# A change to a kernel

A Trainium2 kernel in raw Bass. Each change is traced through the code before it is run; then its result is given, and at the end why.

## The inputs

From the reference program:

~~~python
kernel_name = 'mk_conv_attn_hybrid_d2_conv_nhwc384_r4_0fae6f'
~~~

The reference program's inputs, by name, type and shape:

~~~text
x: float32 [8, 32, 32, 96]
L0_conv_qkv_w: float32 [96, 288]
L0_conv_qkv_b: float32 [288]
L0_conv_proj_w: float32 [96, 96]
L0_conv_proj_b: float32 [96]
L0_conv_rel_pos_h: float32 [63, 16]
L0_conv_rel_pos_w: float32 [63, 16]
L1_attn_w_attn: float32 [96, 288]
L1_attn_w_proj: float32 [96, 96]
L1_ffn_gate_w: float32 [96, 4]
L1_ffn_gate_b: float32 [4]
L1_ffn_w1: float32 [4, 96, 384]
L1_ffn_b1: float32 [4, 384]
L1_ffn_w2: float32 [4, 384, 96]
L1_ffn_b2: float32 [4, 96]
~~~

## The kernel

This version passes the check below. Parts that the changes do not touch are left out, as marked.

~~~python
from contextlib import ExitStack
import concourse.bass as bass
from concourse import mybir
F32 = mybir.dt.float32
F32R = mybir.dt.float32r
BF16 = mybir.dt.bfloat16
ALU = mybir.AluOpType
ACT = mybir.ActivationFunctionType
AX = mybir.AxisListType.X
B, HS, WS, C = 8, 32, 32, 96
T = HS * WS
NH, HD = 6, 16
P = 128
NT = T // P
HALF = 512
NC = T // HALF
PAIRS = NH // 2
NE, HID = 4, 384
HJ = HID // P
GROUP = C // 32
SCALE = HD ** -0.5
BIG = 1.0e30
WIN = 2 * HS - 1
GN_EPS, LN_EPS, GATE_EPS = 1e-5, 1e-5, 1e-9
REL_STEP = 4
REL_FILLS = HS // REL_STEP
ATT_FILLS = NH * NT
Q_SLOTS = (0, 0, 1, 1, 0, 2)
K_SLOTS = (0, 1, 0, 1, 2, 0)
C_ID, C_GRP, C_TIE, C_S1, C_S2, C_END = 0, 128, 224, 240, 241, 242
STAGES = ("p_gn", "p_qkv0", "gn", "attn1", "p_rel", "lead", "turn", "attn0", "qkv0", "attn0b", "norm", "mix")
LEAD = 8
def max_cols(layer, t, kc):
    return max(0, min(HALF, (t + 1) * P - kc * HALF)) if layer else HALF
def max_steps(layer, heads):
    return [(h, t, kc) for h in heads for t in range(NT) for kc in range(NC) if max_cols(layer, t, kc)]
MAX_STEPS = {"attn0": max_steps(0, range(2, NH)), "attn1": max_steps(1, range(2, NH)), "lead": max_steps(0, range(2))}
PER_PAIR = [len(MAX_STEPS[s]) // (PAIRS - 1) for s in ("attn0", "attn1")]
LEAD_EARLY = 8
MAXES = [("max", i) for i in range(2 * NT)]
MIX = ([("val0", 0), ("val0", 1)] + [("rel", g) for g in range(6)]
# ... lines 42 to 48 left out
    if stage in ("p_gn", "p_qkv0", "p_rel"):
        return kind == "first"
    if stage in ("gn", "qkv0", "rel"):
        return kind in ("first", "second", "body")
    if stage in ("attn1", "turn", "norm", "a"):
        return kind != "first"
    return kind != "last"
def parts(kind):
    return [p for p in ("rel", "a", "next_mix") if there(p, kind)]
def part_of(what):
    return "a" if what[0] in ("up", "down", "back", "gate") else "rel" if what[0] in ("rel", "val0") else "next_mix"
def steps(stage, kind):
    return [x for x in MIX if part_of(x) in parts(kind)]
def fills(stage, kind):
    return [x for x in steps(stage, kind) if x[0] in ("up", "rel", "max", "res", "tr", "qk", "val", "val0")]
def by_act(what):
    return what[0] in ("up", "tr", "val", "val0")
_ATT = {"attn0": 1, "attn1": 1}
_PROJ = {"norm": 1, "next_mix": 1}
_DEN = {"turn": 1, "next_mix": 1}
_GN = {"p_gn": 1, "gn": 1}
_QKV0 = {"p_qkv0": 1, "qkv0": 1}
_LEVELS = {"p_qkv0": 2, "qkv0": 2, "next_mix": 2}
_NORMS = {**_GN, **_PROJ}
INCS = {
    "xt_in": {"gn": 16}, "x0_in": {"attn0": 16}, "out_done": {"a": 16},
    "gstat": _GN, "xnt_gn": _GN,
    "var_ready": _NORMS, "ln_var": _NORMS, "rs0": _NORMS,
    "t_full": {"p_qkv0": 4, "attn1": ATT_FILLS, "p_rel": REL_FILLS, "attn0": 2 * NT, "qkv0": 2,
               "attn0b": ATT_FILLS - 2 * NT, "rel": REL_FILLS + 2, "a": NE * HJ, "next_mix": 6 + 2 * NT},
    "s_full": {**{s: len(m) for s, m in MAX_STEPS.items()}, "norm": 4, "a": 2 * NE},
    "m_full": {"attn1": PAIRS, "lead": 1, "attn0": PAIRS - 1, "a": 1},
    "gsum_full": _GN, "gsum_free": _GN,
# ... lines 82 to 99 left out
for _r in "tsmy":
    INCS[f"{_r}_free"] = dict(INCS[f"{_r}_full"])
INCS["ta_free"] = {"p_qkv0": 2, "rel": 2, "a": NE * HJ, "next_mix": 3}
INCS["t_free"] |= {"p_qkv0": 2, "rel": REL_FILLS, "a": 0, "next_mix": 3 + 2 * NT}
START = 2
def kind_of(it):
    if it is None:
        return "first"
    return "body" if not isinstance(it, int) else {0: "second", B - 2: "pre"}.get(it, "last")
def incs(sem, stage, kind):
    table = INCS[sem]
    if stage == "mix":
        return sum(table.get(p, 0) for p in parts(kind))
    return table.get(stage, 0) if there(stage, kind) else 0
def before(sem, stage, kind):
    return sum(incs(sem, s, kind) for s in STAGES[:STAGES.index(stage)])
def total(sem, kind):
    return before(sem, "mix", kind) + incs(sem, "mix", kind)
PER = {s: total(s, "body") for s in INCS}
def upto(sem, it, stage, n):
    kind = kind_of(it)
    here = START + before(sem, stage, kind) + n
    if it is None:
        return here
    here += total(sem, "first")
    if kind == "second":
        return here
    if kind == "last":
        return here + total(sem, "second") + (B - 3) * PER[sem] + total(sem, "pre")
    return it * PER[sem] + (total(sem, "second") - PER[sem] + here)
def att_t(layer, n):
    return ("attn0b", n - 2 * NT) if layer == 0 and n >= 2 * NT else (f"attn{layer}", n)
def att_m(layer, p):
    return ("attn1", p) if layer else ("attn0", p - 1) if p else ("lead", 0)
def next_layer0(it):
    return kind_of(it) in ("first", "second", "body")
def next_lead(it):
    return kind_of(it) != "last"
def t_slot(stage, n):
    return n % 2
def s_bank(stage, n):
    return n % 2
def q_from(layer, kt):
    return kt * P if layer else 0
def build(nc, x_tok, x_t, consts, hots, masks, w_qkv0, b_qkv0, w_p0, b_p0, rel_h, rel_w, w_qkv1, w_p1, gate_w, gate_b,
          w1, b1, w2, b2, out):
    with ExitStack() as ctx:
        def sb(name, shape, dt=F32):
            return ctx.enter_context(nc.sbuf_tensor(name, shape, dt))
        def ps(name, shape):
            return ctx.enter_context(nc.psum_tensor(name, shape, F32))
        sems = {n: ctx.enter_context(nc.semaphore(n)) for n in INCS}
# ... lines 152 to 159 left out
        t_full = sems["t_full"]
# ... lines 161 to 166 left out
        lvl3 = sems["lvl3"]
# ... lines 168 to 170 left out
        spill_q = sems["spill_q"]
        spill_k = sems["spill_k"]
        qr_in = sems["qr_in"]
        ab_in = sems["ab_in"]
# ... lines 175 to 188 left out
        gate_max_ready = sems["gate_max_ready"]
        gate_exp_ready = sems["gate_exp_ready"]
        dve_chain = sems["dve_chain"]
        t_free = sems["t_free"]
        s_free = sems["s_free"]
        m_free = sems["m_free"]
        y_free = sems["y_free"]
        const_in = ctx.enter_context(nc.semaphore("const_in"))
        setup = ctx.enter_context(nc.semaphore("setup"))
        first_x = ctx.enter_context(nc.semaphore("first_x"))
# ... lines 199 to 201 left out
        ident_b = sb("ident_b", [P, P], BF16)
        mask_q = sb("mask_q", [P, P], BF16)
        mask_k = sb("mask_k", [P, P], BF16)
# ... lines 205 to 221 left out
        split = sb("split", [C, 2, 3, T], BF16)
        resid = sb("resid", [C, T])
        qr = sb("qr", [C + 1, NH, T], BF16)
        kr = sb("kr", [C + 1, NH, T], BF16)
        qa = sb("qa", [P, NH, T], BF16)
        ka = sb("ka", [P, NH, T], BF16)
        qb = sb("qb", [C + 1, NH, T], F32R)
        kb = sb("kb", [C + 1, NH, T], F32R)
# ... lines 230 to 254 left out
        psT = ps("psT", [P, 2, T])
# ... lines 256 to 258 left out
        scr = nc.dram_tensor("scr", [C, 2, 3, T], BF16).ap()
        scr32 = nc.dram_tensor("scr32", [C, 4, T], F32).ap()
        scr_d = scr.rearrange("(h d) s l t -> d s l h t", d=HD)
        scr1 = nc.dram_tensor("scr1", [C, 2, 3, T], BF16).ap()
# ... lines 263 to 276 left out
        def _(sp):
# ... lines 278 to 281 left out
            def fill_slots(dst, src_d, s, slots, heads, done):
                for n, l in enumerate(slots):
                    sp.dma_start(dst[n * HD:(n + 1) * HD, heads, :], src_d[:, s, l, heads]).then_inc(done, 16)
            def gather(it, layer, p):
                sp.wait_ge(o_free, upto("o_free", it, f"attn{layer}", p + 1))
                for hh in range(2):
                    for c in range(NC):
                        h, j = 2 * p + hh, 32 * (2 * hh + c)
                        rows, cols = slice(h * HD, (h + 1) * HD), slice(c * HALF, (c + 1) * HALF)
                        sp.dma_start(au[rows, cols], ot[j:j + HD, p, :]).then_inc(au_in, 16)
                        sp.dma_start(lb[rows, cols], ot[j + HD:j + 2 * HD, p, :]).then_inc(au_in, 16)
            def spill_q0(it, st):
                sp.wait_ge(lvl3, upto("lvl3", it, st, 1))
                sp.dma_start(scr[:, 0], split[:, 0]).then_inc(spill_q, 16)
                sp.wait_ge(wide3, upto("wide3", it, st, 1))
                sp.dma_start(scr32[:, 0:2], qb_raw[0:C, 0:2, :]).then_inc(spill_q, 16)
                sp.wait_ge(lvl3, upto("lvl3", it, st, 2))
                sp.dma_start(scr[:, 1], split[:, 1]).then_inc(spill_k, 16)
                sp.wait_ge(spill_q, upto("spill_q", it, st, 32))
                fill_slots(qr, scr_d, 0, Q_SLOTS, slice(0, NH), qr_in)
            def spill_k0(it, st):
                sp.wait_ge(wide3, upto("wide3", it, st, 2))
                sp.dma_start(scr32[:, 2:4], qb_raw[0:C, 2:4, :]).then_inc(spill_k, 16)
                sp.wait_ge(spill_k, upto("spill_k", it, st, 32))
            def operands0(heads):
                fill_slots(qa, scr_d, 0, Q_SLOTS[:4], heads, ab_in)
                fill_slots(ka, scr_d, 1, K_SLOTS[:4], heads, ab_in)
                for n in range(2):
                    rows = slice(64 + n * HD, 64 + (n + 1) * HD)
                    sp.dma_start(qb_raw[rows, heads, :], scr32_d[:, n, heads]).then_inc(ab_in, 16)
                    sp.dma_start(kb_raw[rows, heads, :], scr32_d[:, 3 - n, heads]).then_inc(ab_in, 16)
            def slots1(it):
                sp.wait_ge(lvl3, upto("lvl3", it, "mix", 1))
# ... lines 315 to 323 left out
            def load_x(row):
                sp.dma_start(xg[0:C, :], x_t[row]).then_inc(xt_in, 16)
            def attention1(it):
                if next_layer0(it):
                    load_x(it + 2)
                for p in range(PAIRS):
                    gather(it, 1, p)
            def attention0(it, row):
                sp.wait_ge(t_free, upto("t_free", it, "attn0", 0))
                sp.dma_start(x0[:, :, :], x_tok[row]).then_inc(x0_in, 16)
                gather(it, 0, 0)
                if next_layer0(it):
                    spill_q0(it, "qkv0")
                gather(it, 0, 1)
                if next_layer0(it):
                    spill_k0(it, "qkv0")
                    operands0(slice(0, 4))
                gather(it, 0, 2)
                if next_layer0(it):
                    operands0(slice(4, NH))
                slots1(it)
            def store(it, row):
                sp.wait_ge(y_free, upto("y_free", it, "mix", NE))
                sp.dma_start(out[row], x2[:, :, :]).then_inc(out_done, 16)
            sp.wait_ge(setup, n_setup)
            sp.dma_start(xg[0:C, :], x_t[0]).then_inc(first_x, 16)
            sp.wait_ge(ta_free, upto("ta_free", None, "p_qkv0", 2))
            load_x(1)
            spill_q0(None, "p_qkv0")
            spill_k0(None, "p_qkv0")
            operands0(slice(0, 4))
            operands0(slice(4, NH))
            attention0(None, 0)
# ... lines 357 to 371 left out
        def _(pe):
            mm = nc.tensor.matmul
            def take_t(it, stage, n):
                pe.wait_ge(t_free, upto("t_free", it, stage, n - 1))
                return psT[:, t_slot(stage, n), :]
# ... lines 377 to 386 left out
            def qk(layer, o, s):
                k, w, x = C + 1 - layer, wqkv[layer], (xg, xnt)[layer]
                for c in range(NC):
                    last = mm(o[0:C, c * HALF:(c + 1) * HALF], w[0:k, s * C:(s + 1) * C],
                              x[0:k, c * HALF:(c + 1) * HALF], start=True, stop=True)
                last.then_inc(t_full, 1)
            def val(layer, o, half):
                k, w, x = C + 1 - layer, wqkv[layer], (xg, xnt)[layer]
                for i in range(4):
                    t = 4 * half + i
                    last = mm(o[:, i * C:(i + 1) * C], x[0:k, t * P:(t + 1) * P], w[0:k, 2 * C:3 * C],
                              start=True, stop=True)
                last.then_inc(t_full, 1)
# ... lines 400 to 409 left out
            def max_scores(it, st, fill):
                h, t, kc = MAX_STEPS[st][fill]
                layer = 1 if st == "attn1" else 0
                n = max_cols(layer, t, kc)
                pe.wait_ge(s_free, upto("s_free", it, st, fill - 1))
                bank = psS[:, s_bank(st, fill), :]
                q, k, rows = ((qa, ka, P), (qr, kr, C))[layer]
                diagonal = layer == 1 and (t + 1) * P <= (kc + 1) * HALF
                last = mm(bank[:, 0:n], q[0:rows, h, t * P:(t + 1) * P], k[0:rows, h, kc * HALF:kc * HALF + n],
                          start=True, stop=not diagonal)
                if diagonal:
                    last = mm(bank[:, n - P:n], ident_b[:, :], mask_q[:, :], start=False, stop=True)
                last.then_inc(s_full, 1)
            def transpose_max(it, layer, p):
                ms, n = att_m(layer, p)
                if layer == 1 and p == 0:
                    pe.wait_ge(t_free, upto("t_free", it, ms, 0))
                else:
                    pe.wait_ge(rowmax, upto("rowmax", it, ms, p if layer else n + 1))
                pe.wait_ge(m_free, upto("m_free", it, ms, n))
                mm(psM[0:2 * NT, 0:P], mrow[:, p % 2, :], ident, is_transpose=True, start=True,
                   stop=True).then_inc(m_full, 1)
            def attention(it, layer):
                st, v = f"attn{layer}", vs[layer]
                def scores(p, kt, hh):
                    h, q0, ks = 2 * p + hh, q_from(layer, kt), slice(kt * P, (kt + 1) * P)
                    o = take_t(it, *att_t(layer, (p * NT + kt) * 2 + hh))
                    for c in range(NC):
                        a, b = max(q0, c * HALF), (c + 1) * HALF
                        if a >= b:
                            continue
                        if layer == 0:
                            mm(o[:, a:b], ka[:, h, ks], qa[:, h, a:b], start=True, stop=False)
                            last = mm(o[:, a:b], kb[:, h, ks], qb[:, h, a:b], start=False, stop=True)
                        else:
                            last = mm(o[:, a:b], kr[:, h, ks], qr[:, h, a:b], start=True, stop=a != q0)
                            if a == q0:
                                last = mm(o[:, a:a + P], ident_b[:, :], mask_k[:, :], start=False, stop=True)
                    last.then_inc(t_full, 1)
                def values(p, kt):
                    q0 = q_from(layer, kt)
                    if kt == 0:
                        pe.wait_ge(o_free, upto("o_free", it, st, p))
                    for hh in range(2):
                        ts, n = att_t(layer, (p * NT + kt) * 2 + hh)
                        pe.wait_ge(t_free, upto("t_free", it, ts, n + 1))
                        for c in range(NC):
                            a, j = max(q0, c * HALF), 32 * (2 * hh + c)
                            if a >= (c + 1) * HALF:
                                continue
                            end = NT if layer == 0 else (c + 1) * HALF // P
                            last = mm(psO[j:j + 2 * HD, a - c * HALF:HALF], v[:, kt, 2 * p + hh, :],
                                      probs[:, (2 * kt + hh) % 4, a:(c + 1) * HALF], start=kt == 0, stop=kt == end - 1)
                        last.then_inc(p_used, 1)
                n = PER_PAIR[layer]
                lead = layer == 1 and next_lead(it)
                if layer == 1:
                    pe.wait_ge(y_free, upto("y_free", it, st, 0))
                    transpose_max(it, 1, 0)
                    pe.wait_ge(l1_in, upto("l1_in", it, "attn1", 0))
                    for fill in range(LEAD):
                        max_scores(it, st, fill)
                for p in range(PAIRS):
                    next_q = layer == 0 and p == 1 and next_layer0(it)
                    skip = LEAD if layer == 1 and p == 0 or next_q else 0
                    ahead = [(st, f) for f in range(p * n + skip, (p + 1) * n)] if p + 1 < PAIRS else []
                    if lead and p:
                        early = range(LEAD_EARLY) if p == 1 else range(LEAD_EARLY, len(MAX_STEPS["lead"]))
                        ahead += [("lead", f) for f in early]
                    cut = [min(len(ahead), len(ahead) * i // (2 * NT - 4)) for i in range(2 * NT + 1)]
                    if next_q:
                        next_qkv(it, "qkv0", n)
                    if layer == 0:
                        pe.wait_ge(negmax_in, upto("negmax_in", it, st, 16 * p))
                    else:
                        pe.wait_ge(negmax_in, upto("negmax_in", it, st, 16 * (p + 1)))
                    for kt in range(NT):
                        for hh in range(2):
                            scores(p, kt, hh)
                            if hh == 1 and kt >= 1:
                                values(p, kt - 1)
                            for stage, fill in ahead[cut[2 * kt + hh]:cut[2 * kt + hh + 1]]:
                                if stage == "lead" and fill == 0:
                                    pe.wait_ge(ab_in, upto("ab_in", it, "lead", 0))
                                max_scores(it, stage, fill)
                        if kt == 1 and layer == 1 and p == 1 and next_layer0(it):
                            group_means(it, "gn")
                        if kt == NT - 2 and p + 1 < PAIRS:
                            transpose_max(it, layer, p + 1)
# ... lines 499 to 538 left out
            def gate_scores(it):
                pe.wait_ge(s_free, upto("s_free", it, "mix", 0))
                pe.wait_ge(m_free, upto("m_free", it, "mix", 0))
                for t in range(NT):
                    last = mm(psM[:, t * NE:(t + 1) * NE], xf[:, t * P:(t + 1) * P], gw[:, :], start=True, stop=True)
                last.then_inc(m_full, 1)
# ... lines 545 to 622 left out
            def group_means(it, st):
                pe.wait_ge(gstat, upto("gstat", it, st, 1))
                mm(psM[0:C, 256:258], group, gst[:, :], start=True, stop=True).then_inc(gsum_full, 1)
            def next_qkv(it, st, first=None):
                def maxima(a, b):
                    for fill in range(first + a, first + b) if first is not None else ():
                        max_scores(it, "attn0", fill)
                pe.wait_ge(xnt_gn, upto("xnt_gn", it, "gn" if st == "qkv0" else "p_gn", 1))
                qk(0, take_t(it, st, 0), 0)
                maxima(0, 2)
                qk(0, take_t(it, st, 1), 1)
                maxima(2, LEAD)
                if st == "p_qkv0":
                    for b in range(2):
                        val(0, take_t(it, st, 2 + b), b)
                    pe.wait_ge(ta_free, upto("ta_free", it, st, 2))
# ... lines 639 to 677 left out
        def _(act):
            A = nc.scalar.activation
            def rstd_guess(it, stage, v, lnv, y):
                act.wait_ge(var_ready, upto("var_ready", it, stage, 1))
                A(lnv, v, ACT.Ln).then_inc(ln_var, 1)
                act.wait_ge(ln_var, upto("ln_var", it, stage, 1))
                A(y, lnv, ACT.Exp, scale=-0.5).then_inc(rs0, 1)
            def exp_table():
                nc.scalar.preload_act_table_set("natural_log_exp_and_others")
            def levels_a(it, stage, layer, s):
                n = s if layer == 0 else fills(stage, kind_of(it)).index(("qk", s))
                if s == 0:
                    act.wait_ge(spill_q, upto("spill_q", it, stage, 0))
                    act.wait_ge(spill_k, upto("spill_k", it, stage, 0))
                act.wait_ge(t_full, upto("t_full", it, stage, n + 1))
                A(split[:, s, 0, :], psT[0:C, t_slot(stage, n), :], ACT.Copy, scale=(1.0, SCALE)[s]).then_inc(lvl1, 1)
            def keep_values(it, stage, layer, b):
                n = 2 + b if stage == "p_qkv0" else fills(stage, kind_of(it)).index(("val" if layer else "val0", b))
                act.wait_ge(t_full, upto("t_full", it, stage, n + 1))
                A(vs[layer][:, 4 * b:4 * b + 4, :, 0:HD],
                  psT[:, t_slot(stage, n), 0:4 * C].rearrange("p (t h d) -> p t h d", t=4, h=NH),
                  ACT.Copy).then_inc(ta_free, 1)
            def levels_b(it, stage, layer, s):
                freed = s + 1
                if layer == 1:
                    fs = fills(stage, kind_of(it))
                    freed = len([f for f in fs[:fs.index(("qk", s)) + 1] if not by_act(f)])
                act.wait_ge(t_free, upto("t_free", it, stage, freed))
                A(split[:, s, 1, :], res_of[s][0:C, :], ACT.Copy).then_inc(lvl2, 1)
            def levels_c(it, stage, s):
                act.wait_ge(lvl1, upto("lvl1", it, stage, s + 1))
                A(wide[:, 2 * s, :], split[:, s, 0, :], ACT.Copy)
                act.wait_ge(lvl3, upto("lvl3", it, stage, s + 1))
                A(wide[:, 2 * s + 1, :], split[:, s, 2, :], ACT.Copy).then_inc(wide3, 1)
            def neg_max(it, layer, p):
                ms, n = att_m(layer, p)
                act.wait_ge(m_full, upto("m_full", it, ms, n + 1))
                act.wait_ge(negmax_in, upto("negmax_in", it, ms, 16 * max(p - 1, 0) if layer else 0))
                A(negm[layer][:, p % 2, :], psM[0:2 * NT, 0:P], ACT.Copy, scale=-1.0).then_inc(m_free, 1)
                act.wait_ge(m_free, upto("m_free", it, ms, n + 1))
                row = (qb_raw, qr)[layer][C:C + 1, 2 * p:2 * p + 2, :]
                act.dma_start(row.rearrange("o h (t q) -> o (h t) q", q=P),
                              negm_raw[layer][:, p % 2, :]).then_inc(negmax_in, 16)
            def attention(it, layer):
                st = f"attn{layer}"
                def evacuate(p):
                    if layer == 0 and p == 0 and it is not None:
                        act.wait_ge(att_ready, upto("att_ready", it, "attn0", 0))
                    act.wait_ge(p_used, upto("p_used", it, st, 2 * NT * (p + 1)))
                    act.wait_ge(au_in, upto("au_in", it, st, 0))
                    A(ot[:, p, :], psO, ACT.Copy).then_inc(o_free, 1)
                if layer == 1:
                    neg_max(it, 1, 0)
                    exp_table()
                for p in range(PAIRS):
                    next_q = layer == 0 and next_layer0(it)
                    if next_q and p == 1:
                        for s in range(2):
                            levels_a(it, "qkv0", 0, s)
                    for kt in range(NT):
                        for hh in range(2):
                            n = (p * NT + kt) * 2 + hh
                            ts, m = att_t(layer, n)
                            act.wait_ge(t_full, upto("t_full", it, ts, m + 1))
                            act.wait_ge(p_used, upto("p_used", it, st, max(n - 3, 0)))
                            q0 = q_from(layer, kt)
                            A(probs[:, n % 4, q0:T], psT[:, t_slot(ts, m), q0:T], ACT.Exp).then_inc(t_free, 1)
                        if kt == 0 and p >= 1:
                            evacuate(p - 1)
                        if kt == NT - 2 and p + 1 < PAIRS:
                            neg_max(it, layer, p + 1)
                        elif kt == NT - 2 and layer == 1 and next_lead(it):
                            neg_max(it, 0, 0)
                        if kt == 1 and p == 1 and layer == 1 and next_layer0(it):
                            rstd_guess(it, "gn", gm[:, 3:4], gm[:, 4:5], gm[:, 5:6])
                        if kt == 2 and p == 0 and layer == 0 and it is not None:
                            den(it, "turn")
                        if layer == 0 and p == PAIRS - 1 and it is not None and kt == 2:
                            rstd_guess(it, "norm", sm[:, 5, :], sm[:, 6, :], sm[:, 7, :])
                        if next_q and p == 1 and kt in (0, 1):
                            levels_b(it, "qkv0", 0, kt)
                        if next_q and p == 1 and kt == 3:
                            levels_c(it, "qkv0", 0)
                        if next_q and p == 2 and kt == 1:
                            levels_c(it, "qkv0", 1)
                evacuate(PAIRS - 1)
            def den(it, stage):
                act.wait_ge(au_in, upto("au_in", it, stage, 0))
                act.wait_ge(lvl3, upto("lvl3", it, stage, 0))
                A(il[:, :], lb[:, :], ACT.Ln).then_inc(lnl, 1)
                act.wait_ge(lnl, upto("lnl", it, stage, 1))
                A(il[:, :], il[:, :], ACT.Exp, scale=-1.0).then_inc(il0, 1)
            def rel(it, stage, g, fill):
                if g == 0:
                    act.wait_ge(spill_q, upto("spill_q", it, stage, 0))
                    act.wait_ge(spill_k, upto("spill_k", it, stage, 0))
                act.wait_ge(t_full, upto("t_full", it, stage, fill + 1))
                rows, cols = rel_views(qa, 64, g, psT[:, t_slot(stage, fill), :])
                A(rows[0], rows[1], ACT.Copy).then_inc(rel_lead, 1)
                A(cols[0], cols[1], ACT.Copy).then_inc(rel_lead, 1)
            def tr(it, stage, layer):
                n = fills(stage, kind_of(it)).index(("tr", layer))
                act.wait_ge(t_full, upto("t_full", it, stage, n + 1))
                A(xnt[0:C, :], psT[0:C, t_slot(stage, n), :], ACT.Copy).then_inc(ta_free, 1)
# ... lines 782 to 859 left out
            def level3(it, stage):
                for s in range(1 if stage == "mix" else 2):
                    pool.wait_ge(lvl2, upto("lvl2", it, stage, s + 1))
                    nc.gpsimd.tensor_tensor(split[:, s, 2, :], res_of[s][0:C, :], split[:, s, 1, :],
                                            ALU.subtract).then_inc(lvl3, 1)
            def den(it):
                g = nc.gpsimd
                pool.wait_ge(il0, upto("il0", it, "turn", 1))
                g.tensor_tensor(lb[:, :], lb[:, :], il[:, :], ALU.mult).then_inc(pool_chain, 1)
                pool.wait_ge(pool_chain, upto("pool_chain", it, "turn", 1))
                g.tensor_tensor(lb[:, :], lb[:, :], il[:, :], ALU.mult).then_inc(pool_chain, 1)
                g.tensor_tensor(att[0:C, :], il[:, :], il[:, :], ALU.add).then_inc(pool_chain, 1)
                pool.wait_ge(pool_chain, upto("pool_chain", it, "turn", 3))
                g.tensor_tensor(il[:, :], att[0:C, :], lb[:, :], ALU.subtract).then_inc(pool_chain, 1)
                pool.wait_ge(pool_chain, upto("pool_chain", it, "turn", 4))
                g.tensor_tensor(att[0:C, :], il[:, :], au[:, :], ALU.mult).then_inc(att_ready, 1)
# ... lines 876 to 889 left out
        def _(dve):
            V = nc.vector
            done = [0]
            def ready(ins):
                done[0] += 1
                ins.then_inc(setup, 1)
                dve.wait_ge(setup, done[0])
# ... lines 897 to 920 left out
            def link(it, stage, ins):
                key = (kind_of(it), stage)
                count[key] = count.get(key, 0) + 1
                ins.then_inc(dve_chain, 1)
                dve.wait_ge(dve_chain, upto("dve_chain", it, stage, count[key]))
            def newton(it, stage, v, y, tmp, out):
                dve.wait_ge(rs0, upto("rs0", it, stage, 1))
                link(it, stage, V.tensor_tensor(tmp, y, y, ALU.mult))
                link(it, stage, V.tensor_tensor(tmp, tmp, v, ALU.mult))
                link(it, stage, V.tensor_scalar(tmp, tmp, -0.5, 1.5, ALU.mult, ALU.add))
                link(it, stage, V.tensor_tensor(out, y, tmp, ALU.mult))
            def group_stats(it, st):
                if st == "p_gn":
                    dve.wait_ge(first_x, 16)
                else:
                    dve.wait_ge(xt_in, upto("xt_in", it, st, 16))
                for c in range(NC):
                    ins = V.bn_stats(gs6[:, c, :], xg[0:C, c * HALF:(c + 1) * HALF])
                link(it, st, ins)
                means = gs6[:, :, :].rearrange("p c (k s) -> p (c k) s", s=3)[:, :, 1]
                sqs = gs6[:, :, :].rearrange("p c (k s) -> p (c k) s", s=3)[:, :, 2]
                link(it, st, V.tensor_tensor(gsm[:, 0:4], means, means, ALU.mult))
                V.reduce_sum(gst[:, 0:1], means, AX)
                V.reduce_sum(gsm[:, 4:5], gsm[:, 0:4], AX)
                link(it, st, V.reduce_sum(gsm[:, 5:6], sqs, AX))
                V.scalar_tensor_tensor(out=gst[:, 1:2], in0=gsm[:, 5:6], scalar=4.0 / T, in1=gsm[:, 4:5],
                                       op0=ALU.mult, op1=ALU.add).then_inc(gstat, 1)
            def group_norm(it, st):
                dve.wait_ge(gsum_full, upto("gsum_full", it, st, 1))
                V.tensor_scalar(gm[:, 0:2], psM[0:C, 256:258], 0.25, None, ALU.mult).then_inc(gsum_free, 1)
                dve.wait_ge(gsum_free, upto("gsum_free", it, st, 1))
                link(it, st, V.scalar_tensor_tensor(out=gm[:, 2:3], in0=gm[:, 0:1], scalar=gm[:, 0:1], in1=gm[:, 1:2],
                                                op0=ALU.mult, op1=ALU.subtract))
                V.tensor_scalar(gm[:, 3:4], gm[:, 2:3], -1.0, GN_EPS, ALU.mult, ALU.add).then_inc(var_ready, 1)
                newton(it, st, gm[:, 3:4], gm[:, 5:6], gm[:, 6:7], gm[:, 7:8])
                V.tensor_scalar(xg[0:C, :], xg[0:C, :], gm[:, 0:1], gm[:, 7:8], ALU.subtract,
                                ALU.mult).then_inc(xnt_gn, 1)
            def residual(it, stage, layer, s):
                n = s if layer == 0 else fills(stage, kind_of(it)).index(("qk", s))
                dve.wait_ge(lvl1, upto("lvl1", it, stage, s + 1))
                if layer == 0 and s == 1:
                    dve.wait_ge(att_ready, upto("att_ready", it, stage, 0))
                V.scalar_tensor_tensor(out=res_of[s][0:C, :], in0=psT[0:C, t_slot(stage, n), :],
                                       scalar=(1.0, SCALE)[s], in1=split[:, s, 0, :], op0=ALU.mult,
                                       op1=ALU.subtract).then_inc(t_free, 1)
            def maxima(it, st, fills):
                layer = 1 if st == "attn1" else 0
                for fill in fills:
                    h, t, kc = MAX_STEPS[st][fill]
                    dve.wait_ge(s_full, upto("s_full", it, st, fill + 1))
                    p = h // 2
                    V.reduce_max(mx[layer][:, p % 2, (h % 2) * NT + t, kc:kc + 1],
                                 psS[:, s_bank(st, fill), 0:max_cols(layer, t, kc)], AX).then_inc(s_free, 1)
                    if (fill + 1) % PER_PAIR[layer] == 0:
                        dve.wait_ge(s_free, upto("s_free", it, st, fill + 1))
                        dve.wait_ge(m_full, upto("m_full", it, st, max(p - 1, 0)))
                        V.tensor_tensor(mrow[:, p % 2, :], mx[layer][:, p % 2, :, 0], mx[layer][:, p % 2, :, 1],
                                        ALU.max).then_inc(rowmax, 1)
            def den(it, st):
                dve.wait_ge(il0, upto("il0", it, st, 1))
                link(it, st, V.tensor_tensor(lb[:, :], lb[:, :], il[:, :], ALU.mult))
                link(it, st, V.scalar_tensor_tensor(out=il[:, :], in0=lb[:, :], scalar=2.0, in1=il[:, :],
                                                op0=ALU.subtract, op1=ALU.mult))
                V.scalar_tensor_tensor(out=att[0:C, :], in0=il[:, :], scalar=-1.0, in1=au[:, :], op0=ALU.mult,
                                       op1=ALU.mult).then_inc(att_ready, 1)
# ... lines 986 to 1026 left out
                def over(row):
                    return row.unsqueeze(2).to_broadcast([P, NT, NE])
# ... lines 1029 to 1071 left out
            def rel(it, stage, g, fill):
                o = psT[:, t_slot(stage, fill), :]
                views = zip(rel_views(qa, 64, g, o), rel_views(qb, 0, g, o))
                for i, (lead, rest) in enumerate(views):
                    dve.wait_ge(rel_lead, upto("rel_lead", it, stage, 2 * g + i + 1))
                    ins = V.tensor_tensor(rest[0], rest[1], lead[0], ALU.subtract)
                ins.then_inc(t_free, 1)
# ... lines 1079 to 1102 left out
            def attention1(it):
                per = PER_PAIR[1]
                maxima(it, "attn1", range(per))
                if next_layer0(it):
                    group_stats(it, "gn")
                    maxima(it, "attn1", range(per, per + 10))
                    group_norm(it, "gn")
                    maxima(it, "attn1", range(per + 10, 2 * per))
                else:
                    maxima(it, "attn1", range(per, 2 * per))
                if next_lead(it):
                    maxima(it, "lead", range(len(MAX_STEPS["lead"])))
            def attention0(it):
                per = PER_PAIR[0]
                if next_layer0(it):
                    maxima(it, "attn0", range(per + 2))
                    for s in range(2):
                        residual(it, "qkv0", 0, s)
                    maxima(it, "attn0", range(per + 2, 2 * per))
                else:
                    maxima(it, "attn0", range(2 * per))
            group_stats(None, "p_gn")
            group_norm(None, "p_gn")
            for s in range(2):
                residual(None, "p_qkv0", 0, s)
            for g in range(REL_FILLS):
                rel(None, "p_rel", g, g)
            group_stats(None, "gn")
            group_norm(None, "gn")
            maxima(None, "lead", range(len(MAX_STEPS["lead"])))
            attention0(None)
            mix(None)
# ... lines 1135 to 1164 left out
def _hots(np):
    key = np.arange(T)
    return np.concatenate([key[None, :] // WS == np.arange(HS)[:, None],
                           key[None, :] % WS == np.arange(WS)[:, None]]).astype(np.float32)
def _masks(np):
    i, j = np.arange(P)[:, None], np.arange(P)[None, :]
    return np.concatenate([np.where(j > i, -BIG, 0), np.where(i > j, -BIG, 0)], 1).astype(np.float32)
def kernel(x, L0_conv_qkv_w, L0_conv_qkv_b, L0_conv_proj_w, L0_conv_proj_b, L0_conv_rel_pos_h, L0_conv_rel_pos_w,
# ... lines 1173 to 1176 left out
    def table(r):
        return np.tile(np.asarray(r)[::-1].T, (len(K_SLOTS), 1))
# ... lines 1179 to 1193 left out
    args = [nc.dram_tensor(n, a.shape, mybir.dt.from_np(a.dtype), kind="ExternalInput").ap()
            for n, a in arrays.items()]
    out = nc.dram_tensor("out", (B, P, NT, C), F32, kind="ExternalOutput").ap()
# ... lines 1197 to 1201 left out
~~~

## The check

Each version is built for the chip and then run in the instruction-level simulator with its race detector on. The run must end, and the outputs must be finite and agree with the reference within bounds. A version can fail by a data race, a semaphore race, a deadlock, NaN or inf, wrong values, a read of memory that it has not written, or a refusal by the build. The simulator fills memory that was never written with NaN and refuses most reads of bytes that still belong to an earlier tile.

## Change 1, to the kernel above

~~~diff
--- before.py
+++ after.py
@@ -30,6 +30,7 @@
 C_ID, C_GRP, C_TIE, C_S1, C_S2, C_END = 0, 128, 224, 240, 241, 242
 STAGES = ("p_gn", "p_qkv0", "gn", "attn1", "p_rel", "lead", "turn", "attn0", "qkv0", "attn0b", "norm", "mix")
 LEAD = 8
+QKV_AT = 2 * NT + 2
 def max_cols(layer, t, kc):
     return max(0, min(HALF, (t + 1) * P - kc * HALF)) if layer else HALF
 def max_steps(layer, heads):
@@ -74,8 +75,8 @@
     "xt_in": {"gn": 16}, "x0_in": {"attn0": 16}, "out_done": {"a": 16},
     "gstat": _GN, "xnt_gn": _GN,
     "var_ready": _NORMS, "ln_var": _NORMS, "rs0": _NORMS,
-    "t_full": {"p_qkv0": 4, "attn1": ATT_FILLS, "p_rel": REL_FILLS, "attn0": 2 * NT, "qkv0": 2,
-               "attn0b": ATT_FILLS - 2 * NT, "rel": REL_FILLS + 2, "a": NE * HJ, "next_mix": 6 + 2 * NT},
+    "t_full": {"p_qkv0": 4, "attn1": ATT_FILLS, "p_rel": REL_FILLS, "attn0": QKV_AT, "qkv0": 2,
+               "attn0b": ATT_FILLS - QKV_AT, "rel": REL_FILLS + 2, "a": NE * HJ, "next_mix": 6 + 2 * NT},
     "s_full": {**{s: len(m) for s, m in MAX_STEPS.items()}, "norm": 4, "a": 2 * NE},
     "m_full": {"attn1": PAIRS, "lead": 1, "attn0": PAIRS - 1, "a": 1},
     "gsum_full": _GN, "gsum_free": _GN,
@@ -100,7 +101,8 @@
 for _r in "tsmy":
     INCS[f"{_r}_free"] = dict(INCS[f"{_r}_full"])
 INCS["ta_free"] = {"p_qkv0": 2, "rel": 2, "a": NE * HJ, "next_mix": 3}
-INCS["t_free"] |= {"p_qkv0": 2, "rel": REL_FILLS, "a": 0, "next_mix": 3 + 2 * NT}
+INCS["r_free"] = {"qkv0": 2}
+INCS["t_free"] |= {"p_qkv0": 2, "qkv0": 0, "rel": REL_FILLS, "a": 0, "next_mix": 3 + 2 * NT}
 START = 2
 def kind_of(it):
     if it is None:
@@ -128,7 +130,7 @@
         return here + total(sem, "second") + (B - 3) * PER[sem] + total(sem, "pre")
     return it * PER[sem] + (total(sem, "second") - PER[sem] + here)
 def att_t(layer, n):
-    return ("attn0b", n - 2 * NT) if layer == 0 and n >= 2 * NT else (f"attn{layer}", n)
+    return ("attn0b", n - QKV_AT) if layer == 0 and n >= QKV_AT else (f"attn{layer}", n)
 def att_m(layer, p):
     return ("attn1", p) if layer else ("attn0", p - 1) if p else ("lead", 0)
 def next_layer0(it):
@@ -189,7 +191,7 @@
         gate_max_ready = sems["gate_max_ready"]
         gate_exp_ready = sems["gate_exp_ready"]
         dve_chain = sems["dve_chain"]
-        t_free = sems["t_free"]
+        t_free, r_free = sems["t_free"], sems["r_free"]
         s_free = sems["s_free"]
         m_free = sems["m_free"]
         y_free = sems["y_free"]
@@ -290,18 +292,19 @@
                         rows, cols = slice(h * HD, (h + 1) * HD), slice(c * HALF, (c + 1) * HALF)
                         sp.dma_start(au[rows, cols], ot[j:j + HD, p, :]).then_inc(au_in, 16)
                         sp.dma_start(lb[rows, cols], ot[j + HD:j + 2 * HD, p, :]).then_inc(au_in, 16)
-            def spill_q0(it, st):
+            def spill_levels(it, st):
                 sp.wait_ge(lvl3, upto("lvl3", it, st, 1))
                 sp.dma_start(scr[:, 0], split[:, 0]).then_inc(spill_q, 16)
+                sp.wait_ge(lvl3, upto("lvl3", it, st, 2))
+                sp.dma_start(scr[:, 1], split[:, 1]).then_inc(spill_k, 16)
+                sp.wait_ge(spill_q, upto("spill_q", it, st, 16))
+                fill_slots(qr, scr_d, 0, Q_SLOTS, slice(0, NH), qr_in)
+            def spill_wide(it, st):
                 sp.wait_ge(wide3, upto("wide3", it, st, 1))
                 sp.dma_start(scr32[:, 0:2], qb_raw[0:C, 0:2, :]).then_inc(spill_q, 16)
-                sp.wait_ge(lvl3, upto("lvl3", it, st, 2))
-                sp.dma_start(scr[:, 1], split[:, 1]).then_inc(spill_k, 16)
-                sp.wait_ge(spill_q, upto("spill_q", it, st, 32))
-                fill_slots(qr, scr_d, 0, Q_SLOTS, slice(0, NH), qr_in)
-            def spill_k0(it, st):
                 sp.wait_ge(wide3, upto("wide3", it, st, 2))
                 sp.dma_start(scr32[:, 2:4], qb_raw[0:C, 2:4, :]).then_inc(spill_k, 16)
+                sp.wait_ge(spill_q, upto("spill_q", it, st, 32))
                 sp.wait_ge(spill_k, upto("spill_k", it, st, 32))
             def operands0(heads):
                 fill_slots(qa, scr_d, 0, Q_SLOTS[:4], heads, ab_in)
@@ -333,10 +336,10 @@
                 sp.dma_start(x0[:, :, :], x_tok[row]).then_inc(x0_in, 16)
                 gather(it, 0, 0)
                 if next_layer0(it):
-                    spill_q0(it, "qkv0")
+                    spill_levels(it, "qkv0")
                 gather(it, 0, 1)
                 if next_layer0(it):
-                    spill_k0(it, "qkv0")
+                    spill_wide(it, "qkv0")
                     operands0(slice(0, 4))
                 gather(it, 0, 2)
                 if next_layer0(it):
@@ -349,8 +352,8 @@
             sp.dma_start(xg[0:C, :], x_t[0]).then_inc(first_x, 16)
             sp.wait_ge(ta_free, upto("ta_free", None, "p_qkv0", 2))
             load_x(1)
-            spill_q0(None, "p_qkv0")
-            spill_k0(None, "p_qkv0")
+            spill_levels(None, "p_qkv0")
+            spill_wide(None, "p_qkv0")
             operands0(slice(0, 4))
             operands0(slice(4, NH))
             attention0(None, 0)
@@ -431,21 +434,27 @@
                    stop=True).then_inc(m_full, 1)
             def attention(it, layer):
                 st, v = f"attn{layer}", vs[layer]
-                def scores(p, kt, hh):
+                def scores(p, kt, hh, between):
                     h, q0, ks = 2 * p + hh, q_from(layer, kt), slice(kt * P, (kt + 1) * P)
-                    o = take_t(it, *att_t(layer, (p * NT + kt) * 2 + hh))
+                    ts, n = att_t(layer, (p * NT + kt) * 2 + hh)
+                    if ts == "attn0b" and n < 2 and next_layer0(it):
+                        pe.wait_ge(r_free, upto("r_free", it, "qkv0", n + 1))
+                        o = psT[:, t_slot(ts, n), :]
+                    else:
+                        o = take_t(it, ts, n)
                     for c in range(NC):
                         a, b = max(q0, c * HALF), (c + 1) * HALF
-                        if a >= b:
-                            continue
-                        if layer == 0:
-                            mm(o[:, a:b], ka[:, h, ks], qa[:, h, a:b], start=True, stop=False)
-                            last = mm(o[:, a:b], kb[:, h, ks], qb[:, h, a:b], start=False, stop=True)
-                        else:
-                            last = mm(o[:, a:b], kr[:, h, ks], qr[:, h, a:b], start=True, stop=a != q0)
-                            if a == q0:
-                                last = mm(o[:, a:a + P], ident_b[:, :], mask_k[:, :], start=False, stop=True)
-                    last.then_inc(t_full, 1)
+                        if a < b:
+                            if layer == 0:
+                                mm(o[:, a:b], ka[:, h, ks], qa[:, h, a:b], start=True, stop=False)
+                                last = mm(o[:, a:b], kb[:, h, ks], qb[:, h, a:b], start=False, stop=True)
+                            else:
+                                last = mm(o[:, a:b], kr[:, h, ks], qr[:, h, a:b], start=True, stop=a != q0)
+                                if a == q0:
+                                    last = mm(o[:, a:a + P], ident_b[:, :], mask_k[:, :], start=False, stop=True)
+                        if c == NC - 1:
+                            last.then_inc(t_full, 1)
+                        between()
                 def values(p, kt):
                     q0 = q_from(layer, kt)
                     if kt == 0:
@@ -471,28 +480,33 @@
                         max_scores(it, st, fill)
                 for p in range(PAIRS):
                     next_q = layer == 0 and p == 1 and next_layer0(it)
-                    skip = LEAD if layer == 1 and p == 0 or next_q else 0
+                    skip = LEAD if layer == 1 and p == 0 else 0
                     ahead = [(st, f) for f in range(p * n + skip, (p + 1) * n)] if p + 1 < PAIRS else []
                     if lead and p:
                         early = range(LEAD_EARLY) if p == 1 else range(LEAD_EARLY, len(MAX_STEPS["lead"]))
                         ahead += [("lead", f) for f in early]
-                    cut = [min(len(ahead), len(ahead) * i // (2 * NT - 4)) for i in range(2 * NT + 1)]
-                    if next_q:
-                        next_qkv(it, "qkv0", n)
+                    points, sent = [0], [0]
+                    def between():
+                        points[0] += 1
+                        until = min(len(ahead), len(ahead) * points[0] // (5 * (NT - 2)))
+                        for stage, fill in ahead[sent[0]:until]:
+                            if stage == "lead" and fill == 0:
+                                pe.wait_ge(ab_in, upto("ab_in", it, "lead", 0))
+                            max_scores(it, stage, fill)
+                        sent[0] = until
                     if layer == 0:
                         pe.wait_ge(negmax_in, upto("negmax_in", it, st, 16 * p))
                     else:
                         pe.wait_ge(negmax_in, upto("negmax_in", it, st, 16 * (p + 1)))
                     for kt in range(NT):
                         for hh in range(2):
-                            scores(p, kt, hh)
-                            if hh == 1 and kt >= 1:
-                                values(p, kt - 1)
-                            for stage, fill in ahead[cut[2 * kt + hh]:cut[2 * kt + hh + 1]]:
-                                if stage == "lead" and fill == 0:
-                                    pe.wait_ge(ab_in, upto("ab_in", it, "lead", 0))
-                                max_scores(it, stage, fill)
-                        if kt == 1 and layer == 1 and p == 1 and next_layer0(it):
+                            scores(p, kt, hh, between)
+                        if kt >= 1:
+                            values(p, kt - 1)
+                        between()
+                        if kt == 0 and next_q:
+                            next_qkv(it, "qkv0")
+                        if kt == 0 and layer == 1 and p == 1 and next_layer0(it):
                             group_means(it, "gn")
                         if kt == NT - 2 and p + 1 < PAIRS:
                             transpose_max(it, layer, p + 1)
@@ -623,15 +637,10 @@
             def group_means(it, st):
                 pe.wait_ge(gstat, upto("gstat", it, st, 1))
                 mm(psM[0:C, 256:258], group, gst[:, :], start=True, stop=True).then_inc(gsum_full, 1)
-            def next_qkv(it, st, first=None):
-                def maxima(a, b):
-                    for fill in range(first + a, first + b) if first is not None else ():
-                        max_scores(it, "attn0", fill)
+            def next_qkv(it, st):
                 pe.wait_ge(xnt_gn, upto("xnt_gn", it, "gn" if st == "qkv0" else "p_gn", 1))
-                qk(0, take_t(it, st, 0), 0)
-                maxima(0, 2)
-                qk(0, take_t(it, st, 1), 1)
-                maxima(2, LEAD)
+                for s in range(2):
+                    qk(0, take_t(it, st, s), s)
                 if st == "p_qkv0":
                     for b in range(2):
                         val(0, take_t(it, st, 2 + b), b)
@@ -698,11 +707,14 @@
                   psT[:, t_slot(stage, n), 0:4 * C].rearrange("p (t h d) -> p t h d", t=4, h=NH),
                   ACT.Copy).then_inc(ta_free, 1)
             def levels_b(it, stage, layer, s):
-                freed = s + 1
-                if layer == 1:
-                    fs = fills(stage, kind_of(it))
-                    freed = len([f for f in fs[:fs.index(("qk", s)) + 1] if not by_act(f)])
-                act.wait_ge(t_free, upto("t_free", it, stage, freed))
+                if stage == "qkv0":
+                    act.wait_ge(r_free, upto("r_free", it, stage, s + 1))
+                else:
+                    freed = s + 1
+                    if layer == 1:
+                        fs = fills(stage, kind_of(it))
+                        freed = len([f for f in fs[:fs.index(("qk", s)) + 1] if not by_act(f)])
+                    act.wait_ge(t_free, upto("t_free", it, stage, freed))
                 A(split[:, s, 1, :], res_of[s][0:C, :], ACT.Copy).then_inc(lvl2, 1)
             def levels_c(it, stage, s):
                 act.wait_ge(lvl1, upto("lvl1", it, stage, s + 1))
@@ -731,9 +743,6 @@
                     exp_table()
                 for p in range(PAIRS):
                     next_q = layer == 0 and next_layer0(it)
-                    if next_q and p == 1:
-                        for s in range(2):
-                            levels_a(it, "qkv0", 0, s)
                     for kt in range(NT):
                         for hh in range(2):
                             n = (p * NT + kt) * 2 + hh
@@ -744,19 +753,22 @@
                             A(probs[:, n % 4, q0:T], psT[:, t_slot(ts, m), q0:T], ACT.Exp).then_inc(t_free, 1)
                         if kt == 0 and p >= 1:
                             evacuate(p - 1)
+                        if next_q and p == 1 and kt == 0:
+                            for s in range(2):
+                                levels_a(it, "qkv0", 0, s)
                         if kt == NT - 2 and p + 1 < PAIRS:
                             neg_max(it, layer, p + 1)
                         elif kt == NT - 2 and layer == 1 and next_lead(it):
                             neg_max(it, 0, 0)
-                        if kt == 1 and p == 1 and layer == 1 and next_layer0(it):
+                        if kt == 2 and p == 1 and layer == 1 and next_layer0(it):
                             rstd_guess(it, "gn", gm[:, 3:4], gm[:, 4:5], gm[:, 5:6])
                         if kt == 2 and p == 0 and layer == 0 and it is not None:
                             den(it, "turn")
                         if layer == 0 and p == PAIRS - 1 and it is not None and kt == 2:
                             rstd_guess(it, "norm", sm[:, 5, :], sm[:, 6, :], sm[:, 7, :])
-                        if next_q and p == 1 and kt in (0, 1):
-                            levels_b(it, "qkv0", 0, kt)
-                        if next_q and p == 1 and kt == 3:
+                        if next_q and p == 1 and kt in (1, 2):
+                            levels_b(it, "qkv0", 0, kt - 1)
+                        if next_q and p == 1 and kt == 4:
                             levels_c(it, "qkv0", 0)
                         if next_q and p == 2 and kt == 1:
                             levels_c(it, "qkv0", 1)
@@ -945,13 +957,14 @@
                 link(it, st, V.reduce_sum(gsm[:, 5:6], sqs, AX))
                 V.scalar_tensor_tensor(out=gst[:, 1:2], in0=gsm[:, 5:6], scalar=4.0 / T, in1=gsm[:, 4:5],
                                        op0=ALU.mult, op1=ALU.add).then_inc(gstat, 1)
-            def group_norm(it, st):
+            def group_var(it, st):
                 dve.wait_ge(gsum_full, upto("gsum_full", it, st, 1))
                 V.tensor_scalar(gm[:, 0:2], psM[0:C, 256:258], 0.25, None, ALU.mult).then_inc(gsum_free, 1)
                 dve.wait_ge(gsum_free, upto("gsum_free", it, st, 1))
                 link(it, st, V.scalar_tensor_tensor(out=gm[:, 2:3], in0=gm[:, 0:1], scalar=gm[:, 0:1], in1=gm[:, 1:2],
                                                 op0=ALU.mult, op1=ALU.subtract))
                 V.tensor_scalar(gm[:, 3:4], gm[:, 2:3], -1.0, GN_EPS, ALU.mult, ALU.add).then_inc(var_ready, 1)
+            def group_norm(it, st):
                 newton(it, st, gm[:, 3:4], gm[:, 5:6], gm[:, 6:7], gm[:, 7:8])
                 V.tensor_scalar(xg[0:C, :], xg[0:C, :], gm[:, 0:1], gm[:, 7:8], ALU.subtract,
                                 ALU.mult).then_inc(xnt_gn, 1)
@@ -962,7 +975,7 @@
                     dve.wait_ge(att_ready, upto("att_ready", it, stage, 0))
                 V.scalar_tensor_tensor(out=res_of[s][0:C, :], in0=psT[0:C, t_slot(stage, n), :],
                                        scalar=(1.0, SCALE)[s], in1=split[:, s, 0, :], op0=ALU.mult,
-                                       op1=ALU.subtract).then_inc(t_free, 1)
+                                       op1=ALU.subtract).then_inc(r_free if stage == "qkv0" else t_free, 1)
             def maxima(it, st, fills):
                 layer = 1 if st == "attn1" else 0
                 for fill in fills:
@@ -1105,9 +1118,11 @@
                 maxima(it, "attn1", range(per))
                 if next_layer0(it):
                     group_stats(it, "gn")
-                    maxima(it, "attn1", range(per, per + 10))
+                    maxima(it, "attn1", range(per, per + 6))
+                    group_var(it, "gn")
+                    maxima(it, "attn1", range(per + 6, per + 22))
                     group_norm(it, "gn")
-                    maxima(it, "attn1", range(per + 10, 2 * per))
+                    maxima(it, "attn1", range(per + 22, 2 * per))
                 else:
                     maxima(it, "attn1", range(per, 2 * per))
                 if next_lead(it):
@@ -1115,19 +1130,22 @@
             def attention0(it):
                 per = PER_PAIR[0]
                 if next_layer0(it):
-                    maxima(it, "attn0", range(per + 2))
+                    ahead = per + per * 5 // (5 * (NT - 2))
+                    maxima(it, "attn0", range(ahead))
                     for s in range(2):
                         residual(it, "qkv0", 0, s)
-                    maxima(it, "attn0", range(per + 2, 2 * per))
+                    maxima(it, "attn0", range(ahead, 2 * per))
                 else:
                     maxima(it, "attn0", range(2 * per))
             group_stats(None, "p_gn")
+            group_var(None, "p_gn")
             group_norm(None, "p_gn")
             for s in range(2):
                 residual(None, "p_qkv0", 0, s)
             for g in range(REL_FILLS):
                 rel(None, "p_rel", g, g)
             group_stats(None, "gn")
+            group_var(None, "gn")
             group_norm(None, "gn")
             maxima(None, "lead", range(len(MAX_STEPS["lead"])))
             attention0(None)
~~~

### Trace

1. The hunks in order.
 - `QKV_AT = 18`. `t_full`: `attn0` 16→18, `attn0b` 32→30, since `ATT_FILLS` is 48.
 - New semaphore `r_free` {qkv0: 2}. `t_free` in `qkv0` becomes 0. `att_t` splits at 18.
 - SP: `spill_levels` (scr rows for q and k, then the `qr` fill) and `spill_wide` (both scr32 spills), in the queue and the prologue.
 - PE: `scores` calls `between()` per 512-column half, the first two `attn0b` fills wait on `r_free`, and `ahead` is spread over points. `next_qkv` moves after kt 0 of pair 1, and `group_means` moves to kt 0.
 - ACT: `levels_a` after the kt 0 exps and `evacuate(0)`, `levels_b` at kt 1 and 2, `levels_c(0)` at kt 4, `rstd_guess` at kt 2.
 - DVE: `group_norm` is split into `group_var` and `group_norm`. `residual` increments `r_free` in qkv0. The `maxima` ranges are recut.

2. Are the psT slots still matched? `t_slot` is n % 2. The stage sizes 18, 2 and 30 are even, so parity runs on across boundaries. `attn0` fills 16 and 17 use slots 0 and 1. `next_qkv` s=0 waits `t_free` at `attn0` + 17 (fill 16 read) and writes slot 0. s=1 waits for 18 and writes slot 1. ACT alone increments `t_free` there, in order.

3. Can `attn0b` fill 0 overwrite slot 0 too early? It waits `r_free` 1. That comes from `residual(0)`, which waits `lvl1` 1 from ACT's `levels_a(0)`, so both readers have finished. Fill 1 waits `r_free` 2 in the same way. Fill 2 uses `take_t` with `t_free` = 18 + 0 + 1, which is fill 0 of `attn0b` read. For kind "pre", `qkv0` is absent and fill 0 uses `take_t` at 17, correct for slot 0. The slots hold.

4. `r_free` counts: first, second and body have 2 each, pre and last 0. For it=1, `it*PER + (2-2+START+n)` is 2+START+n plus what came before. The increments ahead of it=1 are first 2 and second 2, a sum of 4. In `upto`, `here += total(sem, "first")` supplies 2 and `it*PER` supplies 2, so the value is START+4+n, correcting the shorter sum just given. All waits lie under `next_layer0`. `r_free` enters INCS before `PER` and before `sems` is made. The code that raises semaphores to START is left out.

5. Maximum scores in layer 0. `PER_PAIR[0]` = 64/2 = 32. Each kt makes 2·2+1 = 5 points and the divisor is 30. Pair 0 sends fills 0..31 by the end of kt 5, before `transpose_max` at kt 6. In pair 1 after kt 0, `32*5//30` = 5, so fills 32..36 are sent and then `next_qkv` runs. DVE has `ahead` = 32 + 5 = 37, so `range(37)` ends at fill 36 and the residuals follow. The next fill, 37, goes out at point 6 and waits for fill 35. Fill 39 waits for fill 37, read after both residuals, which need only `levels_a` and `att_ready`. `att_ready` comes from the turn stage, whose ACT part sits at pair 0, kt 2. No cycle.

6. ACT in pair 1: exps 16 and 17, then `evacuate(0)` on 16 `p_used`. The last `values` of a pair is in a left-out line, but `evacuate(0)` stood there before. It then runs `levels_a`, whose `t_full` waits are met by PE right after kt 0 and whose PE waits are on exps already issued. Exp 18 waits `t_full` at 18+2+1, and PE needs only `r_free` 1. `levels_b(0)` at kt 1 and `levels_b(1)` at kt 2 wait on `r_free` alone. `levels_c(0)` waits `lvl3` from Pool, fed by `lvl2`. That closes.

7. Does `levels_c` overwrite a live `qb`? The spill lines place its q rows in `qb_raw[0:C, 0:2]`, heads 0 and 1, last read by pair 0 scores that ACT has already met through `t_full`. Heads 2 and 3 are written at pair 2, kt 1, after all pair 1 fills. No overlap.

8. Layer 1, pair 1. `PER_PAIR[1]` = 24. `ahead` holds 24 attn1 fills and 8 lead fills, 32 in all. After kt 0, fills 24..28 are sent and `group_means` waits `gstat`. DVE reaches that after fill 23 and `xt_in`, both free of this PE wait. DVE then takes 24..29; fill 29 goes out at point 6, after `group_means`. `group_var` waits `gsum_full`, already issued. ACT waits `var_ready` at kt 2, when PE is past point 6. DVE takes 30..45 (index 21 leaves at point 21, kt 4) and then waits `rs0`, which ACT gives at kt 2. Fill 47 (index 23) leaves at point 23, so `rowmax` 2 arrives for kt 6. No deadlock.

9. psM bank conflict from the earlier `group_means`? ACT's `neg_max(1, 1)` reads the bank in pair 0, kt 6. PE waits `negmax_in` 32 before pair 1, and that DMA follows `m_free`. DVE reads columns 256:258 after `gsum_full`. The next PE write is `transpose_max(…,2)`, which waits the `rowmax` that DVE gives after `group_var`. The Trainium skill's page on PSUM asks for ordering by bank × quadrant, and these waits give it.

10. Split group norm: `link` counts in "gn" stay 3 + 1 + 4. `newton` waits `rs0`, which ACT gives after `var_ready`, so `gm[:, 3:4]` is complete. `maxima` between them touches neither `gm` nor `dve_chain`.

11. `scores` with kt ≥ 4 in layer 1: c=0 has no matmul but still calls `between()`. c=1 always has a < b, so `last` is set before `then_inc`. Accumulation pairs in psT finish before `between()`, and max scores go to psS.

12. SP spills: could the wait for `spill_q` 16 be met by other increments? Only the `scr[:, 0]` DMA is in flight on it. ACT's `levels_a` waited for all earlier ones, and the wide DMA is issued later. The Trainium skill's DMA page warns about two DMAs sharing a semaphore at an intermediate count; here `spill_k` has two in flight but is waited only at 32. `operands0` overwrites `qb_raw` rows 64.. only after `spill_q` 32 and `spill_k` 32, both in `spill_wide`. `gather(it, 0, 1)` before it waits `o_free` 2, so pair 1 has ended its reads of heads 0..3. The prologue has the same order, and no printed wait of ACT or Pool holds back `lvl3` 2 for a wide spill.

13. `residual(1)` runs later than before. ACT's `den` waits `lvl3` before writing `il`, so Pool's reads of the residual buffers precede that write. The `res_of` definition is left out, and the order of its users is otherwise kept.

14. Weighing: no fault follows from the printed lines. The riskiest new access is the score matmul of `attn0b` fill 0 into psT slot 0, closed by `pe.wait_ge(r_free, upto("r_free", it, "qkv0", n + 1))` together with the `lvl1` wait in `residual`. The remaining risk is in left-out code for START. The forecast is that the version passes.

Verdict before the run: it passes the check (chance of passing: 90 in 100).

### Result

The version passed the check. It also gave the right result on a Trainium2 chip.

## Why change 1 passed

A near version failed with a semaphore race:

~~~text
SemaphoreRace: PE (I-1110) waits for semaphore $140 t_free >= 32, which can be met by DVE (I-9708) (incremented it to 32) and also by Activation (I-6986) (incremented it to 33): on hardware the wait may pass after either.
~~~

From that version to this one (the hunks that bear on the fault; one other is left out):

~~~diff
--- before.py
+++ after.py
@@ -102,5 +102,6 @@
     INCS[f"{_r}_free"] = dict(INCS[f"{_r}_full"])
 INCS["ta_free"] = {"p_qkv0": 2, "rel": 2, "a": NE * HJ, "next_mix": 3}
-INCS["t_free"] |= {"p_qkv0": 2, "rel": REL_FILLS, "a": 0, "next_mix": 3 + 2 * NT}
+INCS["r_free"] = {"qkv0": 2}
+INCS["t_free"] |= {"p_qkv0": 2, "qkv0": 0, "rel": REL_FILLS, "a": 0, "next_mix": 3 + 2 * NT}
 START = 2
 def kind_of(it):
@@ -436,5 +437,10 @@
                 def scores(p, kt, hh, between):
                     h, q0, ks = 2 * p + hh, q_from(layer, kt), slice(kt * P, (kt + 1) * P)
-                    o = take_t(it, *att_t(layer, (p * NT + kt) * 2 + hh))
+                    ts, n = att_t(layer, (p * NT + kt) * 2 + hh)
+                    if ts == "attn0b" and n < 2 and next_layer0(it):
+                        pe.wait_ge(r_free, upto("r_free", it, "qkv0", n + 1))
+                        o = psT[:, t_slot(ts, n), :]
+                    else:
+                        o = take_t(it, ts, n)
                     for c in range(NC):
                         a, b = max(q0, c * HALF), (c + 1) * HALF
@@ -702,9 +708,12 @@
                   ACT.Copy).then_inc(ta_free, 1)
             def levels_b(it, stage, layer, s):
-                freed = s + 1
-                if layer == 1:
-                    fs = fills(stage, kind_of(it))
-                    freed = len([f for f in fs[:fs.index(("qk", s)) + 1] if not by_act(f)])
-                act.wait_ge(t_free, upto("t_free", it, stage, freed))
+                if stage == "qkv0":
+                    act.wait_ge(r_free, upto("r_free", it, stage, s + 1))
+                else:
+                    freed = s + 1
+                    if layer == 1:
+                        fs = fills(stage, kind_of(it))
+                        freed = len([f for f in fs[:fs.index(("qk", s)) + 1] if not by_act(f)])
+                    act.wait_ge(t_free, upto("t_free", it, stage, freed))
                 A(split[:, s, 1, :], res_of[s][0:C, :], ACT.Copy).then_inc(lvl2, 1)
             def levels_c(it, stage, s):
@@ -967,5 +976,5 @@
                 V.scalar_tensor_tensor(out=res_of[s][0:C, :], in0=psT[0:C, t_slot(stage, n), :],
                                        scalar=(1.0, SCALE)[s], in1=split[:, s, 0, :], op0=ALU.mult,
-                                       op1=ALU.subtract).then_inc(t_free, 1)
+                                       op1=ALU.subtract).then_inc(r_free if stage == "qkv0" else t_free, 1)
             def maxima(it, st, fills):
                 layer = 1 if st == "attn1" else 0
~~~

The tightest place is psT around `next_qkv`, now directly followed by the pair 1, kt 1 scores. The line that keeps it right is `pe.wait_ge(r_free, upto("r_free", it, "qkv0", n + 1))`: above START, only DVE's `residual` raises `r_free`. `t_free` gets no qkv0 increments and, through the attention stages, is raised by ACT alone.

In the near version `residual` raised `t_free`. From the printed counts, for `it` None: START 2 + `p_qkv0` 2 + `p_rel` 8 + `attn0` 18 + `qkv0` 2 = 32. That is the wait of `attn0b` fill 1, which reuses slot 1. DVE's increment to 32 is likely `residual(1)`. ACT's increment to 33 is likely the exp of `attn0b` fill 0, which needs only that fill's `t_full`, and so only `residual(0)`. If ACT comes first, the count reaches 32 while `residual(1)` may still read slot 1.

The older kernel had the same mixed counts. There `maxima(2, LEAD)` stood between the q/k matmuls and the scores. Its fill `first + 4` waits for DVE's read of `first + 2`, which follows both residuals. This change removed that cover.

The rule, that different unordered increments must not be able to meet one wait, comes from the message.

The trace in hindsight. The forecast was right. Step 3 decided it, with step 2's "ACT alone increments `t_free` there". Step 4 first gives 2+START+n for it=1; the right value, START+4+n, is reached inside the same step. These counts recompute: 37 maxima before the residuals, points 6, 21 and 23, `rowmax` 2, and 3 + 1 + 4 links. The trace closed the slot reuse without naming the removed `maxima(2, LEAD)` cover or why one shared counter would race. Steps 4, 6 and 13 leaned on left-out lines: the raise to START, the last `values` of a pair, and `res_of`. The pass settles those doubts for the checker, and the right chip result agrees.

To carry over. When a change moves work that separated two engines' increments of one semaphore, check for each wait whether the other engine can reach the count first. If it can, give that engine's releases their own semaphore and move every wait on them, as `r_free` does here.
